# Start-up of a raw-Bass LRU plus MoE kernel: activation-table preloads, a staged wait on the down-projection split, and setup work overlapped with routing on the Vector engine

A Trainium2 kernel in raw Bass, reviewed for correctness before it was run.

## The reference

~~~python
import numpy as np
import jax
import jax.numpy as jnp
def _softmax(x, axis=-1):
    return jax.nn.softmax(x, axis=axis)
def _gelu(x):
    return jax.nn.gelu(x, approximate=True)
def _silu(x):
    return jax.nn.silu(x)
def _sigmoid(x):
    return jax.nn.sigmoid(x)
def _layernorm(x, axis=-1, eps=1e-05):
    m = jnp.mean(x, axis=axis, keepdims=True)
    v = jnp.var(x, axis=axis, keepdims=True)
    return (x - m) / jnp.sqrt(v + eps)
def _scatter_add(tgt, idx, src, axis=0):
    return tgt.at[idx].add(src)
def _segment_sum(src, seg, n):
    return jax.ops.segment_sum(src, seg, n)
kernel_name = 'mk_prb_d1_jaxref_r8_bfc176'
def setup_inputs(seed: int=0):
    np.random.seed(seed)
    _w = jnp.asarray
    def _L0_attn_setup():
        import jax, jax.numpy as jnp
        import numpy as np
        BATCH, SEQ, DMODEL, DHID = (4, 512, 128, 128)
        R_MIN, R_MAX = (0.9, 0.99)
        MAX_PHASE = np.pi / 50
        EPS = 1e-05
        key = jax.random.key(seed)
        ks = jax.random.split(key, 8)
        u1 = jax.random.uniform(ks[0], (DHID,)) * (1 - EPS) + EPS
        mag_sq = u1 * (R_MAX ** 2 - R_MIN ** 2) + R_MIN ** 2
        nu_log = jnp.log(-0.5 * jnp.log(mag_sq + EPS))
        u2 = jax.random.uniform(ks[1], (DHID,)) * (1 - EPS) + EPS
        theta_log = jnp.log(MAX_PHASE * u2)
        B_re = jax.random.normal(ks[2], (DHID, DMODEL)) / np.sqrt(2 * DMODEL)
        B_im = jax.random.normal(ks[3], (DHID, DMODEL)) / np.sqrt(2 * DMODEL)
        C_re = jax.random.normal(ks[4], (DMODEL, DHID)) / np.sqrt(DHID)
        C_im = jax.random.normal(ks[5], (DMODEL, DHID)) / np.sqrt(DHID)
        D_skip = jax.random.normal(ks[6], (DMODEL,))
        inputs = jax.random.normal(ks[7], (BATCH, SEQ, DMODEL), dtype=jnp.float32)
        return {'inputs': inputs, 'nu_log': nu_log, 'theta_log': theta_log, 'B_re': B_re, 'B_im': B_im, 'C_re': C_re, 'C_im': C_im, 'D_skip': D_skip}
    _L0_attn_in = _L0_attn_setup()
    def _L0_ffn_setup():
        import jax, jax.numpy as jnp
        import numpy as np
        H = 128
        I = 88
        E = 64
        TOP_K = 8
        NG = 8
        TOPK_GROUP = 4
        N_SHARED = 2
        ROUTED_SCALE = 2.5
        S_I = I * N_SHARED
        def _route(x, gate_w, gate_bias):
            T = x.shape[0]
            logits = x @ gate_w.T
            scores = jax.nn.sigmoid(logits)
            scores_for_choice = scores + gate_bias[None, :]
            grp = scores_for_choice.reshape(T, NG, E // NG)
            group_scores = jnp.sum(jax.lax.top_k(grp, 2)[0], axis=-1)
            _, gidx = jax.lax.top_k(group_scores, TOPK_GROUP)
            gmask = jnp.zeros((T, NG), dtype=scores.dtype).at[jnp.arange(T)[:, None], gidx].set(1.0)
            emask = jnp.repeat(gmask, E // NG, axis=1)
            masked = jnp.where(emask > 0, scores_for_choice, 0.0)
            _, topk_idx = jax.lax.top_k(masked, TOP_K)
            topk_w = jnp.take_along_axis(scores, topk_idx, axis=1)
            topk_w = topk_w / (jnp.sum(topk_w, axis=-1, keepdims=True) + 1e-20)
            topk_w = topk_w * ROUTED_SCALE
            rw = jnp.zeros((T, E), dtype=scores.dtype).at[jnp.arange(T)[:, None], topk_idx].add(topk_w)
            return rw
        def _mlp(x, gw, uw, dw):
            return jax.nn.silu(x @ gw.T) * (x @ uw.T) @ dw.T
        key = jax.random.key(seed)
        ks = jax.random.split(key, 10)
        sc = 0.02
        return {'hidden_states': jax.random.normal(ks[0], (1, 128, H), dtype=jnp.float32), 'gate_w': sc * jax.random.normal(ks[1], (E, H), dtype=jnp.float32), 'gate_bias': sc * jax.random.normal(ks[2], (E,), dtype=jnp.float32), 'Wg': sc * jax.random.normal(ks[3], (E, I, H), dtype=jnp.float32), 'Wu': sc * jax.random.normal(ks[4], (E, I, H), dtype=jnp.float32), 'Wd': sc * jax.random.normal(ks[5], (E, H, I), dtype=jnp.float32), 'Sg': sc * jax.random.normal(ks[6], (S_I, H), dtype=jnp.float32), 'Su': sc * jax.random.normal(ks[7], (S_I, H), dtype=jnp.float32), 'Sd': sc * jax.random.normal(ks[8], (H, S_I), dtype=jnp.float32)}
    _L0_ffn_in = _L0_ffn_setup()
    _d = {'L0_attn_inputs': _L0_attn_in['inputs'], 'L0_attn_nu_log': _L0_attn_in['nu_log'], 'L0_attn_theta_log': _L0_attn_in['theta_log'], 'L0_attn_B_re': _L0_attn_in['B_re'], 'L0_attn_B_im': _L0_attn_in['B_im'], 'L0_attn_C_re': _L0_attn_in['C_re'], 'L0_attn_C_im': _L0_attn_in['C_im'], 'L0_attn_D_skip': _L0_attn_in['D_skip'], 'L0_ffn_gate_w': _L0_ffn_in['gate_w'], 'L0_ffn_gate_bias': _L0_ffn_in['gate_bias'], 'L0_ffn_Wg': _L0_ffn_in['Wg'], 'L0_ffn_Wu': _L0_ffn_in['Wu'], 'L0_ffn_Wd': _L0_ffn_in['Wd'], 'L0_ffn_Sg': _L0_ffn_in['Sg'], 'L0_ffn_Su': _L0_ffn_in['Su'], 'L0_ffn_Sd': _L0_ffn_in['Sd']}
    _x0 = _d['L0_attn_inputs']
    _d['L0_attn_inputs'] = jax.random.normal(jax.random.fold_in(jax.random.key(seed), 1), (16, 256, 128), dtype=_x0.dtype)
    del _x0
    return _d
def reference(L0_attn_inputs, L0_attn_nu_log, L0_attn_theta_log, L0_attn_B_re, L0_attn_B_im, L0_attn_C_re, L0_attn_C_im, L0_attn_D_skip, L0_ffn_gate_w, L0_ffn_gate_bias, L0_ffn_Wg, L0_ffn_Wu, L0_ffn_Wd, L0_ffn_Sg, L0_ffn_Su, L0_ffn_Sd):
    def _L0_attn_ref(inputs, nu_log, theta_log, B_re, B_im, C_re, C_im, D_skip):
        import jax, jax.numpy as jnp
        import numpy as np
        BATCH, SEQ, DMODEL, DHID = (4, 512, 128, 128)
        R_MIN, R_MAX = (0.9, 0.99)
        MAX_PHASE = np.pi / 50
        EPS = 1e-05
        nu = jnp.exp(nu_log)
        theta = jnp.exp(theta_log)
        diag_lambda = jnp.exp(-nu + 1j * theta)
        gamma_log = 0.5 * jnp.log(1 - jnp.exp(-2 * jnp.exp(nu_log)) + EPS)
        B_norm = (B_re + 1j * B_im) * jnp.exp(gamma_log)[:, None]
        inputs_c = inputs.astype(jnp.complex64)
        Bu = jnp.einsum('hd,btd->bth', B_norm, inputs_c)
        def step(h, bu_t):
            h = diag_lambda * h + bu_t
            return (h, h)
        h0 = jnp.zeros((inputs.shape[0], diag_lambda.shape[0]), dtype=Bu.dtype)
        _, hs = jax.lax.scan(step, h0, jnp.swapaxes(Bu, 0, 1))
        hs = jnp.swapaxes(hs, 0, 1)
        C_complex = C_re + 1j * C_im
        out = jnp.einsum('bth,dh->btd', hs, C_complex).real + inputs * D_skip
        return out.astype(jnp.float32)
    def _L0_ffn_ref(hidden_states, gate_w, gate_bias, Wg, Wu, Wd, Sg, Su, Sd):
        import jax, jax.numpy as jnp
        import numpy as np
        H = 128
        I = 88
        E = 64
        TOP_K = 8
        NG = 8
        TOPK_GROUP = 4
        N_SHARED = 2
        ROUTED_SCALE = 2.5
        S_I = I * N_SHARED
        def _route(x, gate_w, gate_bias):
            T = x.shape[0]
            logits = x @ gate_w.T
            scores = jax.nn.sigmoid(logits)
            scores_for_choice = scores + gate_bias[None, :]
            grp = scores_for_choice.reshape(T, NG, E // NG)
            group_scores = jnp.sum(jax.lax.top_k(grp, 2)[0], axis=-1)
            _, gidx = jax.lax.top_k(group_scores, TOPK_GROUP)
            gmask = jnp.zeros((T, NG), dtype=scores.dtype).at[jnp.arange(T)[:, None], gidx].set(1.0)
            emask = jnp.repeat(gmask, E // NG, axis=1)
            masked = jnp.where(emask > 0, scores_for_choice, 0.0)
            _, topk_idx = jax.lax.top_k(masked, TOP_K)
            topk_w = jnp.take_along_axis(scores, topk_idx, axis=1)
            topk_w = topk_w / (jnp.sum(topk_w, axis=-1, keepdims=True) + 1e-20)
            topk_w = topk_w * ROUTED_SCALE
            rw = jnp.zeros((T, E), dtype=scores.dtype).at[jnp.arange(T)[:, None], topk_idx].add(topk_w)
            return rw
        def _mlp(x, gw, uw, dw):
            return jax.nn.silu(x @ gw.T) * (x @ uw.T) @ dw.T
        B, S, _ = hidden_states.shape
        x = hidden_states.reshape(B * S, H)
        rw = _route(x, gate_w, gate_bias)
        expert_out = jax.vmap(lambda gw_, uw_, dw_: _mlp(x, gw_, uw_, dw_))(Wg, Wu, Wd)
        routed = jnp.einsum('eth,te->th', expert_out, rw)
        shared = _mlp(x, Sg, Su, Sd)
        out = (routed + shared).reshape(B, S, H)
        return out
    x = L0_attn_inputs
    xn = _layernorm(x, axis=-1)
    x = x + _L0_attn_ref(xn, L0_attn_nu_log, L0_attn_theta_log, L0_attn_B_re, L0_attn_B_im, L0_attn_C_re, L0_attn_C_im, L0_attn_D_skip) + _L0_ffn_ref(xn, L0_ffn_gate_w, L0_ffn_gate_bias, L0_ffn_Wg, L0_ffn_Wu, L0_ffn_Wd, L0_ffn_Sg, L0_ffn_Su, L0_ffn_Sd)
    return x
_drawn_inputs = setup_inputs
def setup_inputs(seed=0):
    import zlib
    import numpy as np
    out = dict(_drawn_inputs(seed))
    spreads = {}
    factors = {'L0_ffn_gate_w': 8.0,
     'L0_ffn_gate_bias': 8.0,
     'L0_ffn_Wg': 8.0,
     'L0_ffn_Wu': 8.0,
     'L0_ffn_Wd': 8.0,
     'L0_ffn_Sg': 8.0,
     'L0_ffn_Su': 8.0,
     'L0_ffn_Sd': 8.0}
    for name, (base, spread) in spreads.items():
        noise = np.random.default_rng([zlib.crc32(name.encode()), seed]).standard_normal(out[name].shape)
        drawn = base * np.exp(spread * noise) if base else spread * noise
        out[name] = jnp.asarray(drawn.astype(out[name].dtype))
    for name, factor in factors.items():
        out[name] = (out[name] * factor).astype(out[name].dtype)
    return out
~~~

## The kernel before

This version passed the check below.

Parts that the change does not touch are left out, as marked.

~~~python
from contextlib import ExitStack
import concourse.bass as bass
from concourse import mybir
F32 = mybir.dt.float32
F32R = mybir.dt.float32r
ALU = mybir.AluOpType
ACT = mybir.ActivationFunctionType
AX = mybir.AxisListType
P = 128
PI = 3.14159265358979
TWO_PI_A = 6.28125
TWO_PI_B = 2 * PI - TWO_PI_A
ROUND = 12582912.0
GONE = -3.0e38
LN_EPS = 1e-05
LRU_EPS = 1e-05
WEIGHT_EPS = 1e-20
ROUTED_SCALE = 2.5
TOP_GROUPS = 4
DVE_STEPS = ["stats", "mean_var", "xn", "choice", "pair_max", "quad_max", "quad_second", "group_max", "group_second",
             "group_score", "beats", "ties", "order", "rank", "group_mask", "masked", "masked_zero", "top8", "struck",
             "chosen", "chosen_sum", "sum_eps", "sum_inv", "weight", "weight_T"]
DRIVE_STEPS = ["in_im_sin", "in_im_cos", "in_re_cos", "in_re_sin", "scan_re", "scan_im"]
ACT_STEPS = ["x_T", "scores"]
NORM_STEPS = ["var_eps", "rstd"]
POOL_STEPS = ["turned_re", "turned_im", "re_cos", "im_sin", "h_re", "re_sin", "im_cos", "state",
              "skip"]
PE_STEPS = ["x_turn", "logits", "drive_im", "drive_re", "weight_turn", "lru_out"]
POOL_SETUP = ["consts", "masks", "rates", "exponents", "powers", "one_e2", "one_e2_eps", "gamma"]
DVE_SETUP = ["gate_T", "angle", "turns", "whole_turns", "less_a", "less_b", "clamped", "size", "tables", "shared_lo"]
ACT_SETUP = ["sin_cos", "lru_T", "shared_hi"]
PE_SETUP = ["gate_turn", "lru_turn", "shared_turn", "down_turn"]
def after(eng, semaphore, steps, name, n=0):
    eng.wait_ge(semaphore, n * len(steps) + steps.index(name) + 1)
def build(nc, x, nu_log, theta_log, B_re, B_im, C_re, C_im, D_skip, gate_w, gate_bias,
          Wg, Wu, Wd, Sg, Su, Sd, out):
    BATCH, SEQ, D = x.shape
    E, I, _ = Wg.shape
    NG = 8
    PG = E // NG
    T = 512
    SUB = T // P
    NT = BATCH * SEQ // T
    NSEQ = T // SEQ
    R = P // E
    J = I // R
    SC = 2
    SH = Sg.shape[0] // SC
    U = J + SC
    LAG = 3
    HEAD = 5
    BUF = 2
    RING = 4
# ... lines 54 to 57 left out
    with ctx:
        def sb(name, shape, dt=F32):
            return ctx.enter_context(nc.sbuf_tensor(name, shape, dt))
        def pb(name):
            return ctx.enter_context(nc.psum_tensor(name, [P, 512], F32))
        def sem(name):
            return ctx.enter_context(nc.semaphore(name))
        with nc.sbuf_tensor("raw_wg", [P, J, D], F32) as raw_wg, nc.sbuf_tensor("raw_wu", [P, J, D], F32) as raw_wu, \
                nc.sbuf_tensor("raw_wd", [P, D, J], F32) as raw_wd:
# ... lines 67 to 115 left out
        NSG = SUB * NG
# ... lines 117 to 136 left out
        GROUP = 4
        groups = [(m, a) for a in range(0, J, GROUP) for m in range(2)]
        EARLY = 2
        turn_banks = [p_b, p_c]
        ROWS = 16
# ... lines 142 to 148 left out
        stored = sem("stored")
        pool_setup, dve_setup, act_setup, pe_setup = (sem(f"{e}_setup") for e in ("pool", "dve", "act", "pe"))
        pool_step, dve_step, act_step, pe_step = (sem(f"{e}_step") for e in ("pool", "dve", "act", "pe"))
        pool_norm, dve_drive, x_hi_ready, x_lo_ready = (
            sem(s) for s in ("pool_norm", "dve_drive", "x_hi_ready", "x_lo_ready"))
        w_turned, w_hi, w_lo = sem("w_turned"), sem("w_hi"), sem("w_lo")
        wd_hi, wd_lo = sem("wd_hi"), sem("wd_lo")
        g_ready, u_ready, silu_ready, up_ready, hid_ready, hi_ready, lo_ready, y_done = (
            sem(s) for s in ("g_ready", "u_ready", "silu_ready", "up_ready", "hid_ready", "hi_ready", "lo_ready",
                             "y_done"))
        y_moved, y_turned, out_ready = sem("y_moved"), sem("y_turned"), sem("out_ready")
        def rows(j):
            return P if j < J else SH
        def ring_free(eng, semaphore, n, j):
            if j >= RING:
                eng.wait_ge(semaphore, U * n + j - RING + 1)
            elif not first(n):
                last = max(i for i in range(U) if i % RING == j)
                eng.wait_ge(semaphore, U * (n - 1) + last + 1)
        def first(n, tile=0):
# ... lines 169 to 172 left out
        def down_part(k, h):
            return wd[h][:, :].rearrange("p (j d) -> p d j", d=D)[:, pieces[k]:pieces[k] + ROWS, :]
        def raw_down(k):
            return raw_wd[:, pieces[k]:pieces[k] + ROWS, :]
        def turn_bank(i):
            return (p_g[0], p_u[0])[i] if i < EARLY else turn_banks[i % 2]
        turn_after = {j: i for j, i in enumerate(range(EARLY, 16))}
        turn_after.update({24 + 2 * k: i for k, i in enumerate(range(16, len(groups)))})
        block = ctx.enter_context(nc.Block())
        @block.sync
        def _(sp):
# ... lines 184 to 191 left out
            def load_down(k):
                d = pieces[k]
                for r in range(R):
                    sp.dma_start(raw_wd[r::R, d:d + ROWS, :],
                                 Wd[:, d:d + ROWS, r * J:(r + 1) * J]).then_inc(wd_in[k], 16)
            load_down(0)
            sp.dma_start(bias[:, :], gate_bias.partition_broadcast(P)).then_inc(bias_in, 16)
# ... lines 199 to 204 left out
            load_down(2)
            sp.dma_start(raw_sg, Sg.rearrange("(c p) d -> p c d", c=SC)).then_inc(shared_in, 16)
            sp.dma_start(raw_su, Su.rearrange("(c p) d -> p c d", c=SC)).then_inc(shared_in, 16)
            sp.dma_start(raw_sd, Sd).then_inc(shared_in, 16)
            for k in range(3, len(pieces)):
                load_down(k)
            for i in range(EARLY, len(groups)):
                load_group(i)
            sp.dma_start(x_res[:, :, :], x_tiles[0]).then_inc(res_loaded, 16)
# ... lines 214 to 231 left out
        def _(pool):
# ... lines 233 to 267 left out
            def down_lo(k):
                pool.wait_ge(wd_hi, k + 1)
                pool.tensor_tensor(down_part(k, 1), raw_down(k),
                                   down_part(k, 0).bitcast(F32), ALU.subtract).then_inc(wd_lo, 1)
            def turned_re(n):
                after(pool, dve_drive, DRIVE_STEPS, "in_re_cos", n)
                pool.tensor_tensor(lru[:, 0, :], lru[:, 0, :], lru[:, 1, :], ALU.add).then_inc(pool_step, 1)
            def turned_im(n):
                after(pool, dve_drive, DRIVE_STEPS, "in_re_sin", n)
                pool.tensor_tensor(lru[:, 2, :], lru[:, 2, :], lru[:, 3, :], ALU.subtract).then_inc(pool_step, 1)
            def time(table):
                return table[:, :].unsqueeze(1).to_broadcast([P, NSEQ, SEQ])
# ... lines 280 to 291 left out
            def real_state(n):
                after(pool, pool_step, POOL_STEPS, "im_sin", n)
                pool.tensor_tensor(h_re[:, :], h_re[:, :], lru[:, 0, :], ALU.subtract).then_inc(pool_step, 1)
            def re_sin(n):
                pool.tensor_tensor(by_time(h_im[:, :]), by_time(lru[:, 1, :]), time(sin_t), ALU.mult).then_inc(pool_step, 1)
# ... lines 297 to 309 left out
            def lo(n, j):
                k, m = U * n + j, rows(j)
                pool.wait_ge(hi_ready, k + 1)
                pool.tensor_tensor(hid_lo[0:m, j % RING, :], hid[0:m, j % RING, :],
                                   hid_hi[0:m, j % RING, :].bitcast(F32), ALU.subtract).then_inc(lo_ready, 1)
            prepare = {8: norm_scale, 20: turned_re, 22: turned_im, 27: re_cos, 29: im_sin, 31: real_state,
                       33: re_sin, 35: im_cos, 37: state}
            def head(n):
                for j in range(HEAD):
                    lo(n, j)
                    if j == 2:
                        skipped(n)
            for k in range(len(pieces)):
                down_lo(k)
            recurrence = {1: turned_re, 2: turned_im, 4: re_cos, 5: im_sin, 6: real_state, 7: re_sin, 8: im_cos,
                          9: state, 10: skipped}
            for j in range(U):
                lo(0, j)
                if j in recurrence:
                    recurrence[j](0)
                if j in prepare:
                    prepare[j](1)
            head(1)
            with pool.Fori(1, NT - 1) as t:
                for j in range(HEAD, U):
                    lo(t, j)
                    if j in prepare:
                        prepare[j](t + 1)
                head(t + 1)
            for j in range(HEAD, U):
                lo(NT - 1, j)
        @block.scalar
        def _(act):
            def sin_and_cos():
                after(act, dve_setup, DVE_SETUP, "size")
                act.activation(sin_t[:, :], lru[:, 2, 0:SEQ], ACT.Sin)
                act.activation(cos_t[:, :], lru[:, 3, 0:SEQ], ACT.Sin, scale=-1.0,
                               bias=col(HALF_PI)).then_inc(act_setup, 1)
            def lru_in_place():
                after(act, pe_setup, PE_SETUP, "lru_turn")
                act.copy(lru_T[:, 0:3 * P], p_g[1][:, 0:3 * P])
                act.activation(lru_T[:, 3 * P:4 * P], p_g[1][:, 3 * P:4 * P], ACT.Copy,
                               scale=-1.0).then_inc(act_setup, 1)
            def shared_high():
                after(act, pe_setup, PE_SETUP, "shared_turn")
                act.copy(sg[0][:, :], p_u[1][:, 0:SC * SH])
                act.copy(su[0][:, :], p_u[1][:, SC * SH:2 * SC * SH])
                after(act, pe_setup, PE_SETUP, "down_turn")
                act.copy(sd[0][:, :], p_y[0:SH, 0:SC * D]).then_inc(act_setup, 1)
            def x_transposed(n):
                after(act, pe_step, PE_STEPS, "x_turn", n)
                if not first(n):
                    after(act, pool_step, POOL_STEPS, "skip", n - 1)
                    act.wait_ge(x_lo_ready, n)
                act.copy(x_T[:, :], p_a[:, :]).then_inc(act_step, 1)
            def sigmoid(n):
                after(act, pe_step, PE_STEPS, "logits", n)
                if not first(n):
                    after(act, dve_step, DVE_STEPS, "chosen", n - 1)
                act.activation(scores, p_b[:, 0:SUB * E], ACT.Sigmoid).then_inc(act_step, 1)
            def x_high(n):
                after(act, act_step, ACT_STEPS, "x_T", n)
                if not first(n):
                    act.wait_ge(u_ready, U * n)
                act.copy(x_hi[:, :], x_T[:, :]).then_inc(x_hi_ready, 1)
            def silu(n, j):
                k, m = U * n + j, rows(j)
                act.wait_ge(g_ready, k + 1)
                act.activation(p_g[j % 2][0:m, :], p_g[j % 2][0:m, :], ACT.Silu).then_inc(silu_ready, 1)
            def hi(n, j):
                k, m = U * n + j, rows(j)
                act.wait_ge(hid_ready, k + 1)
                ring_free(act, y_done, n, j)
                act.copy(hid_hi[0:m, j % RING, :], hid[0:m, j % RING, :]).then_inc(hi_ready, 1)
            def group_hi(i):
                act.wait_ge(w_turned, i + 1)
                act.copy(group_part(i, 0), turn_bank(i)[:, :]).then_inc(w_hi, 1)
            def down_hi(k):
                act.wait_ge(wd_in[k], 16 * R)
                act.copy(down_part(k, 0), raw_down(k)).then_inc(wd_hi, 1)
            prepare = {14: x_transposed, 16: sigmoid}
            down_hi(0)
            x_transposed(0)
            x_high(0)
            sin_and_cos()
            sigmoid(0)
            down_hi(1)
            group_hi(0)
            group_hi(1)
            lru_in_place()
            down_hi(2)
            shared_high()
            for k in range(3, len(pieces)):
                down_hi(k)
            for j in range(HEAD):
                silu(0, j)
                if j == 1:
                    act.wait_ge(wd_lo, len(pieces))
                if j:
                    hi(0, j - 1)
                if j - 1 in turn_after:
                    group_hi(turn_after[j - 1])
            def rest(t, more):
                for j in range(HEAD, U):
                    silu(t, j)
                    if more and j == U - 1:
                        x_high(t + 1)
                    hi(t, j - 1)
                    if first(t) and j - 1 in turn_after:
                        group_hi(turn_after[j - 1])
                    if more and j in prepare:
                        prepare[j](t + 1)
            def head(t):
                silu(t + 1, 0)
                hi(t, U - 1)
                for j in range(1, HEAD):
                    silu(t + 1, j)
                    hi(t + 1, j - 1)
            rest(0, True)
            head(0)
            with act.Fori(1, NT - 1) as t:
                rest(t, True)
                head(t)
            rest(NT - 1, False)
            hi(NT - 1, U - 1)
        @block.vector
        def _(dve):
            setup_done = [0]
            def setup(ins):
                ins.then_inc(dve_setup, 1)
                setup_done[0] += 1
                dve.wait_ge(dve_setup, setup_done[0])
            def rotation():
                angle, turns, less = (lru[:, k, 0:SEQ] for k in range(3))
                size = lru[:, 3, 0:SEQ]
                after(dve, pool_setup, POOL_SETUP, "rates")
                setup(dve.tensor_scalar(angle, decay[:, :], col(THETA), None, ALU.mult))
                setup(dve.tensor_scalar(turns, angle, 1 / (2 * PI), ROUND, ALU.mult, ALU.add))
                setup(dve.tensor_scalar(turns, turns, ROUND, None, ALU.subtract))
                setup(dve.scalar_tensor_tensor(less, turns, -TWO_PI_A, angle, ALU.mult, ALU.add))
                setup(dve.scalar_tensor_tensor(less, turns, -TWO_PI_B, less, ALU.mult, ALU.add))
                setup(dve.tensor_scalar(less, less, 3.1415925, -3.1415925, ALU.min, ALU.max))
                setup(dve.scalar_tensor_tensor(size, less, -1.0, less, ALU.mult, ALU.max))
            def gate_in_place():
                after(dve, pe_setup, PE_SETUP, "gate_turn")
                setup(dve.tensor_copy(gate_T[:, :], p_c[:, 0:E]))
            def tables():
                after(dve, pool_setup, POOL_SETUP, "gamma")
                after(dve, act_setup, ACT_SETUP, "sin_cos")
                dve.tensor_scalar(gcos_t[:, :], cos_t[:, :], col(GAMMA), None, ALU.mult)
                dve.tensor_scalar(gsin_t[:, :], sin_t[:, :], col(GAMMA), None, ALU.mult)
                setup(dve.tensor_scalar(decay[:, :], decay[:, :], 0.0, col(DECAY), ALU.mult, ALU.add))
            def shared_low():
                after(dve, act_setup, ACT_SETUP, "shared_hi")
                dve.tensor_tensor(sg[1][:, :], p_u[1][:, 0:SC * SH], sg[0][:, :].bitcast(F32), ALU.subtract)
                dve.tensor_tensor(su[1][:, :], p_u[1][:, SC * SH:2 * SC * SH], su[0][:, :].bitcast(F32), ALU.subtract)
                setup(dve.tensor_tensor(sd[1][:, :], p_y[0:SH, 0:SC * D], sd[0][:, :].bitcast(F32), ALU.subtract))
            def group_lo(i):
                dve.wait_ge(w_hi, i + 1)
                dve.tensor_tensor(group_part(i, 1), turn_bank(i)[:, :], group_part(i, 0).bitcast(F32),
                                  ALU.subtract).then_inc(w_lo, 1)
            def time(table):
                return table[:, :].unsqueeze(1).to_broadcast([P, NSEQ, SEQ])
            def by_time(a):
                return a.rearrange("p (s t) -> p s t", t=SEQ)
            def done(name, n):
                after(dve, dve_step, DVE_STEPS, name, n)
            def norm_stats(n):
                dve.wait_ge(x_loaded, 16 * n + 16)
                for s in range(SUB):
                    last = dve.bn_stats(stats[:, s, :], x_in[:, s, :])
                last.then_inc(dve_step, 1)
            def norm_aggregate(n):
                for s in range(SUB):
                    last = dve.bn_aggr(mv[:, s, :], stats[:, s, :])
                last.then_inc(dve_step, 1)
            def normalise(n):
                after(dve, pool_norm, NORM_STEPS, "rstd", n)
                for s in range(SUB):
                    last = dve.tensor_scalar(x_in[:, s, :], x_in[:, s, :], mv[:, s, 0:1], rstd[:, s:s + 1],
                                             ALU.subtract, ALU.mult)
                last.then_inc(dve_step, 1)
            def in_re_cos(n):
                after(dve, pe_step, PE_STEPS, "drive_re", n)
                dve.tensor_tensor(by_time(lru[:, 0, :]), by_time(p_a[:, :]), time(gcos_t), ALU.mult).then_inc(dve_drive, 1)
            def in_im_sin(n):
                after(dve, pe_step, PE_STEPS, "drive_im", n)
                if first(n):
                    after(dve, act_setup, ACT_SETUP, "sin_cos")
                elif first(n, 1):
                    after(dve, pool_step, POOL_STEPS, "state", 0)
                dve.tensor_tensor(by_time(lru[:, 1, :]), by_time(p_c[:, :]), time(gsin_t), ALU.mult).then_inc(dve_drive, 1)
            def in_im_cos(n):
                dve.tensor_tensor(by_time(lru[:, 2, :]), by_time(p_c[:, :]), time(gcos_t), ALU.mult).then_inc(dve_drive, 1)
            def in_re_sin(n):
# ... lines 505 to 517 left out
            def choice_scores(n):
                after(dve, act_step, ACT_STEPS, "scores", n)
                if first(n):
                    dve.wait_ge(bias_in, 16)
                dve.tensor_tensor(choice.rearrange("p (s e) -> p s e", e=E),
                                  scores.rearrange("p (s e) -> p s e", e=E),
                                  bias[:, :].unsqueeze(1).to_broadcast([P, SUB, E]), ALU.add).then_inc(dve_step, 1)
            def pair_max(n):
                c = choice.rearrange("p (g k) -> p g k", k=PG)
                dve.tensor_tensor(hi4, c[:, :, 0:4], c[:, :, 4:8], ALU.max)
                dve.tensor_tensor(lo4, c[:, :, 0:4], c[:, :, 4:8], ALU.min).then_inc(dve_step, 1)
            def quad_max(n):
                dve.tensor_tensor(hi2, hi4[:, :, 0:2], hi4[:, :, 2:4], ALU.max)
                dve.tensor_tensor(mid2, hi4[:, :, 0:2], hi4[:, :, 2:4], ALU.min)
                dve.tensor_tensor(low2, lo4[:, :, 0:2], lo4[:, :, 2:4], ALU.max).then_inc(dve_step, 1)
            def quad_second(n):
                dve.tensor_tensor(second2, mid2, low2, ALU.max).then_inc(dve_step, 1)
            def group_max(n):
                dve.tensor_tensor(best, hi2[:, :, 0], hi2[:, :, 1], ALU.max)
                dve.tensor_tensor(mid1, hi2[:, :, 0], hi2[:, :, 1], ALU.min)
                dve.tensor_tensor(low1, second2[:, :, 0], second2[:, :, 1], ALU.max).then_inc(dve_step, 1)
            def group_second(n):
                dve.tensor_tensor(second, mid1, low1, ALU.max).then_inc(dve_step, 1)
            def group_score(n):
                dve.tensor_tensor(score, best, second, ALU.add).then_inc(dve_step, 1)
            def group_beats(n):
                other = score.rearrange("p (s g) -> p s g", g=NG).unsqueeze(2).to_broadcast([P, SUB, NG, NG])
                own = score.rearrange("p (s g) -> p s g", g=NG).unsqueeze(3).to_broadcast([P, SUB, NG, NG])
                b4, t4 = (a.rearrange("p (s g) h -> p s g h", s=SUB) for a in (beats, ties))
                dve.tensor_tensor(b4, other, own, ALU.is_gt)
                dve.tensor_tensor(t4, other, own, ALU.is_equal).then_inc(dve_step, 1)
            def group_ties(n):
                t3 = ties.rearrange("p (s g) h -> p s (g h)", s=SUB)
                prior = before[:, :, :].rearrange("p g h -> p (g h)").unsqueeze(1).to_broadcast([P, SUB, NG * NG])
                dve.tensor_tensor(t3, t3, prior, ALU.mult).then_inc(dve_step, 1)
            def group_order(n):
                t3 = ties.rearrange("p (s g) h -> p s (g h)", s=SUB)
                b3 = beats.rearrange("p (s g) h -> p s (g h)", s=SUB)
                dve.tensor_tensor(b3, b3, t3, ALU.add).then_inc(dve_step, 1)
            def group_rank(n):
                dve.tensor_reduce(rank, beats, AX.X, ALU.add).then_inc(dve_step, 1)
            def top_groups(n):
                dve.tensor_scalar(group_mask, rank, float(TOP_GROUPS), None, ALU.is_lt).then_inc(dve_step, 1)
            def mask(n):
                dve.tensor_tensor(masked.rearrange("p (g k) -> p g k", k=PG),
                                  choice.rearrange("p (g k) -> p g k", k=PG),
                                  group_mask.unsqueeze(2).to_broadcast([P, NSG, PG]), ALU.mult).then_inc(dve_step, 1)
            def mask_zero(n):
                dve.tensor_scalar(masked_zero, masked, 0.0, None, ALU.add).then_inc(dve_step, 1)
            def choose(n):
                for s in range(SUB):
                    last = dve.max(top8[:, s, :], masked_zero[:, s * E:(s + 1) * E])
                last.then_inc(dve_step, 1)
            def strike(n):
                for s in range(SUB):
                    last = dve.match_replace(struck[:, s * E:(s + 1) * E], top8[:, s, :],
                                             masked_zero[:, s * E:(s + 1) * E], GONE)
                last.then_inc(dve_step, 1)
            def chosen_scores(n):
                dve.scalar_tensor_tensor(chosen, struck, GONE / 2, scores, ALU.is_lt, ALU.mult).then_inc(dve_step, 1)
            def chosen_sum(n):
                dve.tensor_reduce(w_sum, chosen.rearrange("p (s e) -> p s e", e=E), AX.X, ALU.add).then_inc(dve_step, 1)
            def sum_eps(n):
                dve.tensor_scalar(w_sum_eps, w_sum, WEIGHT_EPS, None, ALU.add).then_inc(dve_step, 1)
            def sum_inv(n):
                dve.reciprocal(w_inv, w_sum_eps).then_inc(dve_step, 1)
            def weights(n):
                if not first(n):
                    after(dve, pe_step, PE_STEPS, "weight_turn", n - 1)
                for s in range(SUB):
                    last = dve.tensor_scalar(weight[:, s, :, :],
                                             chosen[:, s * E:(s + 1) * E].unsqueeze(2).to_broadcast([P, E, R]),
                                             w_inv[:, s:s + 1], ROUTED_SCALE, ALU.mult, ALU.mult)
                last.then_inc(dve_step, 1)
            def weight_in(n):
                after(dve, pe_step, PE_STEPS, "weight_turn", n)
                dve.tensor_copy(weight_T[:, :], p_b[:, :]).then_inc(dve_step, 1)
            def x_low(n):
                dve.wait_ge(x_hi_ready, n + 1)
                dve.tensor_tensor(x_lo[:, :], x_T[:, :], x_hi[:, :].bitcast(F32), ALU.subtract).then_inc(x_lo_ready, 1)
            def y_out(n):
                dve.wait_ge(y_done, U * n + U)
                after(dve, pool_step, POOL_STEPS, "skip", n)
                if not (isinstance(n, int) and n == NT - 1):
                    after(dve, pool_step, POOL_STEPS, "state", n + 1)
                dve.tensor_tensor(y_T, p_y[:, :], skip[:, :], ALU.add).then_inc(y_moved, 1)
            def add_x(n):
                dve.wait_ge(y_turned, n + 1)
                dve.wait_ge(res_loaded, 16 * n + 16)
                dve.tensor_tensor(x_res[:, :, :], p_c[:, :].rearrange("p (s d) -> p s d", s=SUB), x_res[:, :, :],
                                  ALU.add).then_inc(out_ready, 1)
            between = {6: "stats", 7: "mean_var", 11: "xn", 18: in_im_sin, 19: in_im_cos, 20: in_re_cos,
                       21: in_re_sin, 22: "choice", 23: "pair_max", 24: "quad_max", 25: scan_re,
                       26: "quad_second", 27: scan_im, 28: "group_max", 29: "group_second", 30: "group_score",
                       31: "beats", 32: "ties", 33: "order", 34: "rank", 35: "group_mask", 36: "masked_zero",
                       37: "top8", 38: "struck", 39: "chosen", 40: "chosen_sum", 41: "sum_inv", 44: "weight_T",
                       45: x_low}
            behind = {35: "masked", 40: "sum_eps", 41: "weight"}
            routing = {"stats": norm_stats, "mean_var": norm_aggregate, "xn": normalise, "choice": choice_scores,
                       "pair_max": pair_max, "quad_max": quad_max, "quad_second": quad_second,
                       "group_max": group_max, "group_second": group_second, "group_score": group_score,
                       "beats": group_beats, "ties": group_ties, "order": group_order, "rank": group_rank,
                       "group_mask": top_groups, "masked": mask, "masked_zero": mask_zero, "top8": choose,
                       "struck": strike, "chosen": chosen_scores, "chosen_sum": chosen_sum, "sum_eps": sum_eps,
                       "sum_inv": sum_inv, "weight": weights, "weight_T": weight_in}
            def unit(n, j, more=False):
                k, m = U * n + j, rows(j)
                dve.wait_ge(u_ready, k + 1)
                up = up_w[0:m, j % BUF, :]
                if j < J:
                    ins = dve.tensor_tensor(up, p_u[j % 2][0:m, :], weight_T[0:m, :], ALU.mult)
                else:
                    ins = dve.tensor_copy(up, p_u[j % 2][0:m, :])
                ins.then_inc(up_ready, 1)
                if more and j - 1 in behind:
                    done(behind[j - 1], n + 1)
                step = between.get(j) if more else None
                if step:
                    routing.get(step, step)(n + 1)
                dve.wait_ge(up_ready, k + 1)
                dve.wait_ge(silu_ready, k + 1)
                ring_free(dve, lo_ready, n, j)
                dve.tensor_tensor(hid[0:m, j % RING, :], p_g[j % 2][0:m, :], up_w[0:m, j % BUF, :],
                                  ALU.mult).then_inc(hid_ready, 1)
                if step in routing:
                    done(step, n + 1)
                if more and j in behind:
                    routing[behind[j]](n + 1)
            def steps(*names):
                for name in names:
                    routing[name](0)
                    done(name, 0)
            steps("stats", "mean_var", "xn")
            gate_in_place()
            rotation()
            tables()
            steps("choice", "pair_max")
            group_lo(0)
            steps("quad_max", "quad_second")
            group_lo(1)
            steps("group_max", "group_second", "group_score")
            x_low(0)
            steps("beats", "ties", "order", "rank", "group_mask", "masked", "masked_zero", "top8")
            shared_low()
            steps("struck", "chosen", "chosen_sum", "sum_eps", "sum_inv", "weight")
            in_im_sin(0)
            in_im_cos(0)
            steps("weight_T")
            dve.wait_ge(wd_lo, (BUF + RING) * T // (ROWS * J) + 1)
            scans = {0: in_re_cos, 1: in_re_sin, 3: scan_re, 5: scan_im}
            for j in range(HEAD):
                unit(0, j)
                if j in scans:
                    scans[j](0)
                if j - 1 in turn_after:
                    group_lo(turn_after[j - 1])
            def rest(t, more):
                for j in range(HEAD, U):
                    unit(t, j, more)
                    if first(t) and j in scans:
                        scans[j](0)
                    if first(t) and j - 1 in turn_after:
                        group_lo(turn_after[j - 1])
            def head(t):
                for j in range(HEAD):
                    unit(t + 1, j)
                    if j == 1:
                        y_out(t)
                    if j == 4:
                        add_x(t)
            rest(0, True)
            head(0)
            with dve.Fori(1, NT - 1) as t:
                rest(t, True)
                head(t)
            rest(NT - 1, False)
            y_out(NT - 1)
            add_x(NT - 1)
        @block.tensor
        def _(pe):
# ... lines 698 to 705 left out
            def shared_turn():
                pe.wait_ge(shared_in, 16 * 3)
                for k, raw in enumerate((raw_sg, raw_su)):
                    for c in range(SC):
                        at = (k * SC + c) * SH
                        last = pe.transpose(p_u[1][:, at:at + SH], raw[:, c, :], ident[0:SH, 0:SH])
                last.then_inc(pe_setup, 1)
                for c in range(SC):
                    last = pe.transpose(p_y[0:SH, c * D:(c + 1) * D], raw_sd[:, c * SH:(c + 1) * SH], ident[:, :])
                last.then_inc(pe_setup, 1)
            def group_turn(i):
                m, a = groups[i]
                pe.wait_ge(w_in[i], 16)
                if i >= EARLY:
                    if i < EARLY + 2:
                        if turn_bank(i) is p_b:
                            after(pe, dve_step, DVE_STEPS, "weight_T", 0)
                        else:
                            after(pe, dve_drive, DRIVE_STEPS, "in_im_cos", 0)
                    else:
                        pe.wait_ge(w_lo, i - 1)
                    if i >= 16:
                        after(pe, act_step, ACT_STEPS, "scores", 1)
                        after(pe, dve_drive, DRIVE_STEPS, "in_im_cos", 1)
                for c in range(GROUP):
                    last = pe.transpose(turn_bank(i)[:, c * P:(c + 1) * P],
# ... lines 732 to 740 left out
            def logits(n):
                after(pe, act_step, ACT_STEPS, "x_T", n)
                if first(n):
                    after(pe, dve_setup, DVE_SETUP, "gate_T")
                elif first(n, 1):
                    pe.wait_ge(w_lo, 16)
# ... lines 747 to 758 left out
            def weight_turn(n):
                after(pe, dve_step, DVE_STEPS, "weight", n)
                if first(n, 1):
                    pe.wait_ge(w_lo, len(groups))
                for s in range(SUB):
                    last = pe.transpose(p_b[:, s * P:(s + 1) * P],
                                        weight[:, s, :, :].rearrange("p e r -> p (e r)"), ident[:, :])
                last.then_inc(pe_step, 1)
            def lru_out(n):
                after(pe, pool_step, POOL_STEPS, "state", n)
                pe.matmul(p_y[:, :], lru_T[:, 2 * P:3 * P], h_re[:, :], start=False, stop=False)
                pe.matmul(p_y[:, :], lru_T[:, 3 * P:4 * P], h_im[:, :], start=False, stop=False).then_inc(pe_step, 1)
            def up(n, j):
                k, m = U * n + j, rows(j)
# ... lines 773 to 776 left out
                if first(n) and j == 1:
                    after(pe, dve_setup, DVE_SETUP, "shared_lo")
                for bank, (w, s), ready in ((p_g[j % 2], (wg, sg), g_ready), (p_u[j % 2], (wu, su), u_ready)):
                    if j < J:
                        w_hi_, w_lo_ = (a[:, j * P:(j + 1) * P] for a in w)
                    else:
                        w_hi_, w_lo_ = (a[:, (j - J) * SH:(j - J + 1) * SH] for a in s)
                    if not (first(n) and j < 2):
                        pe.wait_ge(hid_ready if ready is g_ready else up_ready, k - 1)
# ... lines 786 to 790 left out
            def down(n, j):
                k, m = U * n + j, rows(j)
                pe.wait_ge(lo_ready, k + 1)
                if j == 0 and first(n):
                    pe.wait_ge(wd_lo, len(pieces))
                if j == 0 and not first(n):
                    pe.wait_ge(y_moved, n)
                if j < J:
                    w_hi_, w_lo_ = (a[:, j * D:(j + 1) * D] for a in wd)
                else:
                    w_hi_, w_lo_ = (a[:, (j - J) * D:(j - J + 1) * D] for a in sd)
                h_hi_, h_lo_ = hid_hi[0:m, j % RING, :], hid_lo[0:m, j % RING, :]
                pe.matmul(p_y[:, :], w_lo_, h_hi_, start=(j == 0), stop=False)
                pe.matmul(p_y[:, :], w_hi_, h_hi_, start=False, stop=False)
                pe.matmul(p_y[:, :], w_hi_, h_lo_, start=False, stop=(j == U - 1)).then_inc(y_done, 1)
            def y_turn(n):
                pe.wait_ge(y_moved, n + 1)
# ... lines 808 to 861 left out
_INS = ['L0_attn_inputs', 'L0_attn_nu_log', 'L0_attn_theta_log', 'L0_attn_B_re', 'L0_attn_B_im', 'L0_attn_C_re',
        'L0_attn_C_im', 'L0_attn_D_skip', 'L0_ffn_gate_w', 'L0_ffn_gate_bias', 'L0_ffn_Wg', 'L0_ffn_Wu', 'L0_ffn_Wd',
        'L0_ffn_Sg', 'L0_ffn_Su', 'L0_ffn_Sd']
_OUTS = [((16, 256, 128), 'float32')]
def kernel(**inputs):
# ... lines 867 to 872 left out
    for name in _INS:
        a = _np.ascontiguousarray(inputs[name])
        arrays[f"in_{name}_dram"] = a
        args.append(nc.dram_tensor(f"in_{name}_dram", a.shape, _mybir.dt.from_np(a.dtype), kind="ExternalInput").ap())
    for i, (shape, dtype) in enumerate(_OUTS):
        dt = _mybir.dt.from_np(_np.dtype(dtype))
        args.append(nc.dram_tensor(f"out_{i}_dram", shape, dt, kind="ExternalOutput").ap())
# ... lines 880 to 883 left out
~~~

## The change

The change shortens the time before the first expert units run. The Scalar engine preloads the Sin table at its start and the Silu table while down-projection weights are still being split. Its first two `hid_hi` copies wait only for the `raw_wd` pieces beneath their slots, instead of for all eight. On the Vector engine, `group_lo`, `x_low`, `shared_low` and the first two drive products are issued between a routing step and the wait on that step, so they fill its latency.

~~~diff
--- before.py
+++ after.py
@@ -339,8 +339,9 @@
             for j in range(HEAD, U):
                 lo(NT - 1, j)
         @block.scalar
         def _(act):
+            act.preload_act_table(ACT.Sin)
             def sin_and_cos():
                 after(act, dve_setup, DVE_SETUP, "size")
                 act.activation(sin_t[:, :], lru[:, 2, 0:SEQ], ACT.Sin)
                 act.activation(cos_t[:, :], lru[:, 3, 0:SEQ], ACT.Sin, scale=-1.0,
@@ -398,13 +399,18 @@
             group_hi(1)
             lru_in_place()
             down_hi(2)
             shared_high()
-            for k in range(3, len(pieces)):
+            down_hi(3)
+            down_hi(4)
+            act.preload_act_table(ACT.Silu)
+            for k in range(5, len(pieces)):
                 down_hi(k)
             for j in range(HEAD):
                 silu(0, j)
                 if j == 1:
+                    act.wait_ge(wd_lo, (BUF + RING + 2) * T // (ROWS * J) + 1)
+                if j == 3:
                     act.wait_ge(wd_lo, len(pieces))
                 if j:
                     hi(0, j - 1)
                 if j - 1 in turn_after:
@@ -458,13 +464,14 @@
                 after(dve, act_setup, ACT_SETUP, "sin_cos")
                 dve.tensor_scalar(gcos_t[:, :], cos_t[:, :], col(GAMMA), None, ALU.mult)
                 dve.tensor_scalar(gsin_t[:, :], sin_t[:, :], col(GAMMA), None, ALU.mult)
                 setup(dve.tensor_scalar(decay[:, :], decay[:, :], 0.0, col(DECAY), ALU.mult, ALU.add))
-            def shared_low():
+            def shared_low(n):
                 after(dve, act_setup, ACT_SETUP, "shared_hi")
                 dve.tensor_tensor(sg[1][:, :], p_u[1][:, 0:SC * SH], sg[0][:, :].bitcast(F32), ALU.subtract)
                 dve.tensor_tensor(su[1][:, :], p_u[1][:, SC * SH:2 * SC * SH], su[0][:, :].bitcast(F32), ALU.subtract)
-                setup(dve.tensor_tensor(sd[1][:, :], p_y[0:SH, 0:SC * D], sd[0][:, :].bitcast(F32), ALU.subtract))
+                dve.tensor_tensor(sd[1][:, :], p_y[0:SH, 0:SC * D], sd[0][:, :].bitcast(F32),
+                                  ALU.subtract).then_inc(dve_setup, 1)
             def group_lo(i):
                 dve.wait_ge(w_hi, i + 1)
                 dve.tensor_tensor(group_part(i, 1), turn_bank(i)[:, :], group_part(i, 0).bitcast(F32),
                                   ALU.subtract).then_inc(w_lo, 1)
@@ -642,27 +649,26 @@
                 if step in routing:
                     done(step, n + 1)
                 if more and j in behind:
                     routing[behind[j]](n + 1)
-            def steps(*names):
+            def steps(*names, meanwhile=()):
                 for name in names:
                     routing[name](0)
+                    if name == names[-1]:
+                        for f, arg in meanwhile:
+                            f(arg)
                     done(name, 0)
             steps("stats", "mean_var", "xn")
             gate_in_place()
             rotation()
             tables()
-            steps("choice", "pair_max")
-            group_lo(0)
-            steps("quad_max", "quad_second")
-            group_lo(1)
-            steps("group_max", "group_second", "group_score")
-            x_low(0)
-            steps("beats", "ties", "order", "rank", "group_mask", "masked", "masked_zero", "top8")
-            shared_low()
-            steps("struck", "chosen", "chosen_sum", "sum_eps", "sum_inv", "weight")
-            in_im_sin(0)
-            in_im_cos(0)
+            steps("choice", "pair_max", "quad_max", meanwhile=[(group_lo, 0)])
+            steps("quad_second", "group_max", meanwhile=[(group_lo, 1)])
+            steps("group_second", meanwhile=[(x_low, 0)])
+            steps("group_score", "beats")
+            steps("ties", meanwhile=[(shared_low, 0)])
+            steps("order", "rank", "group_mask", "masked", "masked_zero", "top8", "struck", "chosen", "chosen_sum",
+                  "sum_eps", "sum_inv", "weight", meanwhile=[(in_im_sin, 0), (in_im_cos, 0)])
             steps("weight_T")
             dve.wait_ge(wd_lo, (BUF + RING) * T // (ROWS * J) + 1)
             scans = {0: in_re_cos, 1: in_re_sin, 3: scan_re, 5: scan_im}
             for j in range(HEAD):
~~~

## The check

The check is the build for the chip, then a run in the instruction-level simulator with its race detector on. The run must end, and the outputs must be finite and agree with the reference within bounds. The ways it can end:

A. it passes
B. a data race: two accesses to the same memory (SBUF, PSUM or DRAM) that nothing orders, a PSUM bank conflict among them
C. a semaphore race: a wait that different increments can meet, or an increment or clear that is not ordered with a wait and can change what the wait sees
D. deadlock or hang: instructions wait on each other for ever, whether the build finds the cycle, the simulator stops, or the run times out
E. NaN or inf turns up in an output or on the way
F. wrong values: finite, but they differ from the reference by more than the check allows
G. a read of memory that was never written or still holds another tile's data, or an access out of bounds
H. the build refuses the kernel: no space, an operand or instruction that the hardware rules do not allow, or a check of the builder such as low-precision accumulation
I. the chip stops the program with an error

## The review, before the run

**Staged `wd_lo` wait (highest risk).** `hid_hi` reuses the memory of `raw_wd`.
- Sizes: J = 88/2 = 44, so a piece is ROWS*J = 704 elements per partition. The eight pieces cover 5632.
- The Vector wait `(BUF + RING) * T // (ROWS * J) + 1` = 3072//704 + 1 = 5 implies `up_w` and `hid` fill elements 0..3072. `hid_hi` then plausibly starts at 3072; the allocation lines are not shown.
- The new wait is 4096//704 + 1 = 6 pieces, which covers 4224 elements. Slots 0 and 1 end at 4096.
- `hi(0, 0)` runs at j=1 and `hi(0, 1)` at j=2. The full wait at j=3 precedes `hi(0, 2)`, so no slot is written early.
- `down_lo(k)` waits for `wd_hi`, so `wd_lo` also proves that the Scalar engine's own read of that piece is over.

**What the old full wait gave to others.**
- The Tensor engine has its own `pe.wait_ge(wd_lo, len(pieces))` in `down(0, 0)`, so an incomplete `wd` is not read.
- Pool is the doubtful place. If `hid_lo` follows `hid_hi`, slot 0 is 5120..5632, inside piece 7 (4928..5632).
- `lo(0, 0)` waits only for `hi_ready` ≥ 1, which used to imply `wd_lo` = 8 and now implies 6.
- The Scalar read of piece 7 is still ordered, because Pool waited for `wd_hi` ≥ 8 in `down_lo(7)`.
- What remains is a write after a read on one engine, in program order and on the same partitions. Each Pool core handles its own partitions in order, so this should be safe. Only a checker that demands a semaphore for same-engine write-after-read would object.

**Deadlock.** All eight `down_hi` calls still run once: 0, 1, 2, 3, 4, then 5..7. They all precede the new waits, and Pool's `down_lo` chain needs only `wd_hi`. On the Vector engine, `shared_low` moves ahead of `order`..`top8`. It needs `shared_hi`, hence `shared_turn` and `down_turn`. No visible wait on those engines needs a tile-0 step from `order` to `top8`; the first is `weight_turn` on `weight`, which followed `shared_low` before as well.

**Counts.** The 25 `dve_step` increments keep the order of `DVE_STEPS`, and no `meanwhile` function increments `dve_step`. `dve_setup` gets 1 + 7 + 1 + 1 = 10, matching `DVE_SETUP`. `shared_low` no longer advances `setup_done`, but no `setup` call follows it.

**Dropped wait in `shared_low`.** The Vector engine does not read `sg[1]`, `su[1]` or `sd[1]` afterwards. The Tensor engine waits for `shared_lo` in `up(0, 1)` before overwriting `p_u[1]`, and reaches `p_y` later still. The increment on the last of the three operations covers the first two, as before.

**Overlap inside `steps`.** Every named step is still waited on before the next name.
- `group_lo` writes weight parts and `x_low` writes `x_lo`. In steady state both stay live beside routing scratch, so they cannot share its memory.
- `in_im_sin` and `in_im_cos` write `lru` planes 1 and 2. `weight` touches only `chosen`, `w_inv` and `weight`.
- `drive_im` precedes `weight_turn` in `PE_STEPS`, so waiting for it before `done("weight")` makes no cycle.

**PSUM.** `group_lo` reads `p_g[0]` and `p_u[0]` after `w_hi`. `shared_low` reads `p_u[1]` and `p_y` after `shared_hi`. `in_im_sin` reads `p_c` after `drive_im`. Each is ordered after the other engine's access to that bank.

**Tables.** Copies run under any set, per the Trainium skill's "ScalarE: Activation LUTs" page. Sigmoid depends on the same automatic loads as before. The remaining build risk is whether `preload_act_table` exists and accepts these functions.

**Numerics.** No arithmetic changes.

Least trust: `hid_lo` slot 0 against `down_lo(7)` on Pool.

A 73%, B 14%, C 2%, D 3%, E 1%, F 1%, G 1%, H 4%, I 1%

Forecast: A

## The result

The version failed with a data race.

~~~text
RaceCondition: Single-core race (core 0)
WRITE(hid_lo) without proper synchronization with prior op READ(raw_wd) which is Pool instruction #34, but this WRITE is only synchronized with Pool instructions through #32.
Prior Instruction I-199 :  PL TensorTensor wait:S[wd_hi]>=8 out=[dt.float32r@wd_lo_set+112:[[5632, 128], [1, 16], [128, 44]]] in=[dt.float32@raw_wd_set+4928:[[5632, 128], [1, 704]], dt.float32@wd_hi_set+112:[[5632, 128], [1, 16], [128, 44]]] op=AluOpType.subtract  update:S[wd_lo]++1
Current Instruction I-201 :  PL TensorTensor wait:S[hi_ready]>=1 out=[dt.float32r@hid_lo_set:[[2048, 128], [1, 512]]] in=[dt.float32@work_set+1024:[[3072, 128], [1, 512]], dt.float32@hid_hi_set:[[2048, 128], [1, 512]]] op=AluOpType.subtract  update:S[lo_ready]++1
~~~

## The repair

A later version passed the same check. Against the failing version:

~~~diff
--- before.py
+++ after.py
@@ -315,18 +315,19 @@
             prepare = {8: norm_scale, 20: turned_re, 22: turned_im, 27: re_cos, 29: im_sin, 31: real_state,
                        33: re_sin, 35: im_cos, 37: state}
             def head(n):
                 for j in range(HEAD):
                     lo(n, j)
                     if j == 2:
                         skipped(n)
             for k in range(len(pieces)):
                 down_lo(k)
+            pool.wait_ge(wd_lo, len(pieces))
             recurrence = {1: turned_re, 2: turned_im, 4: re_cos, 5: im_sin, 6: real_state, 7: re_sin, 8: im_cos,
                           9: state, 10: skipped}
             for j in range(U):
                 lo(0, j)
                 if j in recurrence:
                     recurrence[j](0)
                 if j in prepare:
                     prepare[j](1)
             head(1)
~~~

## Why

**The fault.** The lines at fault are the staged wait in the Scalar engine's first loop and the absence of any wait in Pool to match it. The change puts `act.wait_ge(wd_lo, (BUF + RING + 2) * T // (ROWS * J) + 1)` at j == 1 and moves `act.wait_ge(wd_lo, len(pieces))` to j == 3. The first wait is sized for slots 0 and 1 of `hid_hi` alone: 8 * 512 = 4096, and 4096 // 704 + 1 = 6.

**The memory.** `raw_wd` holds 44 * 128 = 5632 elements per partition. The message gives the row widths of the tensors that appear to reuse it: 3072 for `work_set`, 2048 for `hid_hi_set` and 2048 for `hid_lo_set`. If they lie in that order from the start of `raw_wd`, `hid_hi` covers 3072..5120 and `hid_lo` starts at 5120. Slot 0 of `hid_lo` is then 5120..5632, inside piece 7, which the message places at `raw_wd_set+4928` with 704 elements. The allocation lines are left out, so these offsets are inferred. That the two accesses overlap is what the tool reports.

**The order of events.**
- `down_lo(7)` on Pool (I-199) reads piece 7 of `raw_wd`, waits for `wd_hi` >= 8 and raises `wd_lo` to 8 when it completes.
- `lo(0, 0)` follows on Pool (I-201). It waits for `hi_ready` >= 1 and writes `hid_lo` slot 0.
- `hi_ready` reaches 1 in `hi(0, 0)`, which the Scalar engine runs at j == 1 after waiting for `wd_lo` >= 6.

Six increments prove that `down_lo(0)` to `down_lo(5)` are complete. The eight calls stand in a row, so if `down_lo(7)` is Pool instruction #34, `down_lo(5)` is #32. This fits the message: "only synchronized with Pool instructions through #32". The detector followed the chain from `wd_lo` through the Scalar engine to `hi_ready`, but did not take Pool's program order as completion.

Before the change the Scalar engine waited for `wd_lo` = 8 ahead of `hi(0, 0)`. Thus `hi_ready` >= 1 also told Pool that its own last read was over. That order was never written in Pool's code.

**The repair.** It is one line, `pool.wait_ge(wd_lo, len(pieces))`, after the loop over `down_lo` and before the first `lo(0, j)`. In the code shown only `down_lo` raises `wd_lo`, once per piece, so the value 8 means that all eight reads have completed. No later Pool write into this memory can precede them. It runs once, outside the `Fori` loop.

This is a real ordering by completion, so it cures the race rather than hiding it. The staged Scalar wait stays.

**What has nothing to do with it.** The repair leaves the table preloads, the new form of `shared_low`, the `meanwhile` argument of `steps` and the reordered routing as they were. The repaired version passed the same check, so none of these needed changing.

**Not settled.** The exact allocation is not printed. No run shows wrong values from this race. Putting the Scalar engine's full wait back at j == 1 should also restore the order, but that alone, with the rest of the change kept, was not run.

## On a chip

Probably only the checker objects: the Trainium skill's "GPSIMD Engine Reference" says that core k serves the same 16 partitions of every instruction and starts the next one when its share of the current one is done, and both instructions here cover all 128 partitions alike. The hazard which that page reports is a read of partitions that another core wrote; it neither measures nor promises this write after a read within one core. If the write did overtake the read, part of the low half of `wd` would be computed from `hid_lo` data, and no run shows that.

## The review in hindsight

The review found the exact pair, with numbers that fit the message: `hid_lo` slot 0 at 5120..5632, piece 7 at 4928..5632, and `hi_ready` >= 1 now implying only `wd_lo` = 6. It named this the place of least trust and then chose A.

The step that went wrong is: "Each Pool core handles its own partitions in order, so this should be safe. Only a checker that demands a semaphore for same-engine write-after-read would object." The second sentence names the very condition that decided the run, but leaves it open: the forecast took the likely behaviour of the chip as the answer, and nothing was offered to show that the race detector accepts program order between these two Pool instructions. The check is stated to run with that detector on.

The review's own text held the stricter standard. For the Scalar engine it closed the same kind of hazard by completion: "`wd_lo` also proves that the Scalar engine's own read of that piece is over". Asked of Pool, that question has no answer in the code. No `pool.wait_ge(wd_lo, ...)` stands between the `down_lo` loop and `lo(0, 0)`, and `hi_ready` brings proof of only six pieces. The code also makes engines wait on their own semaphores elsewhere, as in `after(pool, pool_step, POOL_STEPS, "im_sin", n)`. B deserved far more than 14%.

## What to carry to other kernels

When a wait is lowered or moved later, list every engine that got its ordering through it, including an engine whose own earlier instructions it covered by way of a semaphore round trip. Recompute with the new count which instructions each downstream semaphore still proves complete. Where scratch memory is used again under a new name, check the last read against the first write even when both are on one engine: for these two Pool instructions the race detector asked for a completed semaphore, not program order. Check a staged wait against every buffer written behind it, not only the one that the waiting engine writes; a buffer that it does not cover needs an ordering of its own, as the repair gave Pool.
